# A change to a kernel

A Trainium2 kernel in raw Bass. Each change is traced through the code before it is run; then its result is given, and at the end why.

## The inputs

From the reference program:

~~~python
kernel_name = 'mk_vit_tower_cls_d1_tok_img256_r4_f965d7'
~~~

The reference program's inputs, by name, type and shape:

~~~text
x: float32 [32, 64, 64, 3]
cls_tok: float32 [1, 1, 64]
L0_tok_fc0_w: float32 [3, 32]
L0_tok_fc0_b: float32 [32]
L0_tok_sw0: float32 [32, 32, 20, 20]
L0_tok_cw0: float32 [32, 32]
L0_tok_cb0: float32 [32]
L0_tok_sw1: float32 [32, 32, 20, 20]
L0_tok_cw1: float32 [32, 32]
L0_tok_cb1: float32 [32]
L0_tok_sw2: float32 [32, 32, 20, 20]
L0_tok_cw2: float32 [32, 32]
L0_tok_cb2: float32 [32]
L0_tok_sw3: float32 [32, 32, 20, 20]
L0_tok_cw3: float32 [32, 32]
L0_tok_cb3: float32 [32]
L0_tok_fc1_w: float32 [32, 64]
L0_tok_fc1_b: float32 [64]
L0_tok_fc2_w: float32 [64, 1]
L0_tok_fc2_b: float32 [1]
L0_attn_w_qkv: float32 [64, 192]
L0_attn_b_qkv: float32 [192]
L0_attn_w_proj: float32 [64, 64]
L0_attn_b_proj: float32 [64]
L0_ffn_gate_w: float32 [64, 64]
L0_ffn_lattice_weights: float32 [64, 64, 64]
L0_ffn_out_w: float32 [64, 64]
L0_ffn_out_b: float32 [64]
L0_ffn_ln_g: float32 [64]
L0_ffn_ln_b: float32 [64]
~~~

## The kernel

This version passes the check below. Parts that the changes do not touch are left out, as marked.

~~~python
from contextlib import ExitStack
import concourse.bass as bass
from concourse import mybir
NIMG, GRID, CH, MODES, LAYERS = 32, 64, 32, 20, 4
FC = 64
RI = 2
B4 = 4
NG = 4
GIMG = B4 * NG
PASSES = NIMG // GIMG
PIX = GRID * GRID
BANK = 512
KYG = MODES // B4
KXD = MODES // B4
MIXB = KYG * KXD
KOUT = RI * MODES
Q = 32
OCT = 8
NOCT = GIMG // OCT
ROUNDS = GIMG // 2
SPW = KYG * KOUT
N_MIX = (MIXB + 3) // 4
SETS = 2
RING = 5
# ... lines 25 to 30 stand in the diff
TABLE = EH0 + 4 * Q
TOK = GRID + 1
HEADS, HD = 8, 8
EXPERTS, TOPK = 64, 6
RADIUS = 32
EPS = 1e-5
NT = NIMG * TOK
BC = 4
NC = NIMG // BC
CT = BC * TOK
NZ = 5
ZT = NT // NZ
VH = HD + 1
LW = EXPERTS + 2
SENTINEL = -3.0e38
LB = 8
# ... lines 47 to 63 left out
    def __init__(self, sem, per_turn, unit=1, credit=0):
        self.sem, self.stride, self.unit, self.credit = sem, per_turn * unit, unit, credit
class Steps:
    def __init__(self, eng):
        self.eng, self.turn = eng, 0
    def wait(self, count, done):
        value = self.turn * count.stride + done * count.unit + count.credit
        if value > 0:
            self.eng.wait_ge(count.sem, value)
    def wait_both(self, count, done, other, other_done):
        self.wait(count, done)
        self.wait(other, other_done)
    def next(self):
        self.turn += 1
def vit_kernel(nc, coords_w, coords_c, expand0, fc0_t, tables, spec_w, fc1_w, fc1_b, fc2_w, fc2_b,
# ... lines 79 to 82 left out
    with ctx:
        def sb(name, shape, dt=F32):
            return ctx.enter_context(nc.sbuf_tensor(name, shape, dt))
        def sem(name):
            return ctx.enter_context(nc.semaphore(name))
        X = sb("X", [128, NG, B4, 4, 4, GRID])
        XC = sb("XC", [128, GIMG, 2, GRID])
        WORK = sb("WORK", [128, 2 * 5120])
        SPEC = sb("SPEC", [128, KYG, MODES, RI * GIMG])
        SW = sb("SW", [128, RING, B4, MODES * CH])
        MIXED = sb("MIXED", [128, MIXB * 128])
        S0 = sb("S0", [128, NOCT * SPW])
        work, spec_mem = WORK[:], SPEC[:].rearrange("p a b c -> p (a b c)")
# ... lines 96 to 101 stand in the diff
        HO = work[:, 8192:10240].rearrange("p (a b) -> p a b", a=4)
        DW = sb("DW", [128, 2, 2 * Q])
        EW = sb("EW", [128, 3 * GRID])
        ident = sb("ident", [128, 128])
        TABLES = sb("TABLES", [128, LAYERS, TABLE])
        E0 = sb("E0", [128, OCT, 128])
        F0 = sb("F0", [CH, OCT, Q])
        W0 = sb("W0", [128, OCT, CH])
        W1 = sb("W1", [128, FC])
        B1 = sb("B1", [128, 1])
        W2 = sb("W2", [128, CH])
        B2 = sb("B2", [128, 1])
        WQKV, WP = sb("WQKV", [GRID, 3 * GRID]), sb("WP", [GRID, GRID])
        BQK, BV, BP = sb("BQK", [GRID, 2]), sb("BV", [TOK, GRID]), sb("BP", [TOK, GRID])
        GATE, WO, OB = sb("GATE", [GRID, EXPERTS]), sb("WO", [128, GRID]), sb("OB", [TOK, GRID])
        LNG, LNB = sb("LNG", [TOK, GRID]), sb("LNB", [TOK, GRID])
        HM = sb("HM", [GRID, HEADS])
        OUTSIDE = sb("OUTSIDE", [TOK, TOK])
        BAND4 = sb("BAND4", [TOK, 4 * TOK])
        T1 = work[:, 0:5120].rearrange("p (s a b) -> p s a b", s=2, a=KOUT)
        TR = work[:, 5120:10240].rearrange("p (r a b c) -> p r a b c", r=2, a=B4, b=MODES)
        PSALL = ctx.enter_context(nc.psum_tensor("PSALL", [128, 8, BANK], F32))
        PS = [PSALL[:, i, :] for i in range(8)]
# ... lines 125 to 131 stand in the diff
        mix_full, mix_ready = Count(sem("mix_full"), N_MIX), Count(sem("mix_ready"), N_MIX)
        piece_used = Count(sem("weights_piece_used"), KYG, credit=KYG - 1)
        piece_in = [Count(sem(f"weights_piece_loaded{i}"), SLOT.count(i), unit=64) for i in range(RING)]
        stored = [Count(sem(f"spectrum_stored{i}"), 1, unit=16 * (b - a)) for i, (a, b) in enumerate(PARTS)]
        loaded_first = [Count(sem(f"first_modes_loaded{i}"), 1, unit=64) for i in range(len(PARTS))]
        loaded = [None] + [Count(sem(f"modes_loaded{g}"), 1, unit=64) for g in range(1, NG)]
        ih_full, g_ready = Count(sem("inverse_rows_full"), 2 * NG), Count(sem("inverse_rows_ready"), 4 * NG, credit=4)
        x_full, x_ready = Count(sem("x_full"), 4 * NG, credit=16), Count(sem("x_ready"), 4 * NG, credit=16)
        c0_full, z0_ready = Count(sem("coords_columns_full"), 1), Count(sem("coords_rows_on_partitions"), NOCT)
        s0_full, s0_ready = Count(sem("coords_spectrum_full"), 1), Count(sem("coords_spectrum_ready"), 1)
        w0_full, w0_ready = Count(sem("fc0_pointwise_full"), 1), Count(sem("fc0_pointwise_ready"), 1)
        xw_in, xc_in = Count(sem("coords_pixels_loaded"), 1, unit=16), Count(sem("coords_loaded"), 1, unit=16)
        fc1_full, fc1_ready = Count(sem("fc1_full"), NF), Count(sem("fc1_ready"), NF)
        fc2_full, fc2_ready = Count(sem("fc2_full"), GIMG), Count(sem("fc2_ready"), GIMG)
        ho_out = Count(sem("hidden_stored"), NG, unit=128)
# ... lines 147 to 216 left out
        SPR = [PSALL[:, 2 * i:2 * i + 2, 0:4 * TOK] for i in range(2)]
        PTP = PSALL[:, 4:6, 0:4 * TOK]
        def tail_sync(sp):
            sp.dma_start(H[1:TOK, NIMG - B4:], hidden_tokens[:, NIMG - B4:]).then_inc(last_h_in, 16)
            sp.dma_start(WE, w_expert).then_inc(we_in, 16)
            for k in range(LK):
                a = slice(k * LB, (k + 1) * LB)
                if k < LK - 1:
                    sp.wait_ge(out_ready, k + 1)
                else:
                    sp.wait_ge(last_ready, 1)
                sp.dma_start(out.rearrange("b t d -> t b d")[:, a], TMP[:, a]).then_inc(out_stored, 16)
            sp.wait_ge(out_stored, 16 * LK)
        def tail_tensor(pe):
            pe.wait_ge(tail_w, 16 * TAIL_LOADS)
            def transposes(c, src, width, dst, full):
                for i in range(BC):
                    m = pe.transpose(dst[0:width, i * TOK:(i + 1) * TOK], src(c * BC + i), ident[0:TOK, 0:TOK])
                m.then_inc(full, 1)
            def qkv(c):
# ... lines 237 to 240 left out
                pe.matmul(PS[2][0:GRID, 0:CT], WQKV[:, 0:GRID], x, start=True, stop=True).then_inc(q_full, 1)
                if c:
                    pe.wait_ge(k_ready, c)
                pe.matmul(PS[3][0:GRID, 0:CT], WQKV[:, GRID:2 * GRID], x, start=True, stop=True).then_inc(k_full, 1)
                if c:
                    pe.wait_ge(v_ready, c)
                for i in range(BC):
                    b = c * BC + i
                    m = pe.matmul(PS[4][0:TOK, i * GRID:(i + 1) * GRID], YT[0:GRID, b * TOK:(b + 1) * TOK],
                                  WQKV[:, 2 * GRID:3 * GRID], start=True, stop=True)
                m.then_inc(v_full, 1)
            def outside_sums(c):
# ... lines 253 to 255 left out
                pe.matmul(PS[5 + c % 2][0:TOK, 0:BC * GRID].rearrange("p (b h e) -> p b h e", b=BC, h=HEADS), OUTSIDE[:],
                          V[:, c * BC:(c + 1) * BC, :, 0:HD], start=True, stop=True).then_inc(nv_full, 1)
            for c in range(NC + 2):
                if c < NC:
# ... lines 260 to 262 left out
                    transposes(c, lambda b: Y[:, b, 0, :], GRID, PS[c % 2], yt_full)
# ... lines 264 to 267 left out
            def scores(b):
# ... lines 269 to 277 left out
                if b == 0:
                    pe.wait_ge(keys_zeroed, 1)
                    pe.wait_ge(probs_zeroed, 1)
                    for i in range(10):
                        pe.matmul(SPR[0][:, 0, :], ident[:], KMZ[:, 0, 0:4, 0:TOK], start=True, stop=True)
# ... lines 283 to 289 left out
            def turn_probs(b):
# ... lines 291 to 293 left out
                for h in range(HEADS):
                    m = pe.transpose(PTP[0:TOK, h // 4, h % 4 * TOK:(h % 4 + 1) * TOK], PR[:, b % 4, h, :],
                                     ident[0:TOK, 0:TOK])
                m.then_inc(pt_full, 1)
            def values(b):
# ... lines 299 to 301 left out
                for h in range(HEADS):
                    at, v = (b % BC * HEADS + h) * VH, (b * HEADS + h) * VH
                    m = pe.matmul(PS[6][0:TOK, at:at + HEADS * VH], PTZ[:, b % 2, h, :], VZ[:, v:v + HEADS * VH],
                                  start=True, stop=True)
                m.then_inc(o_full, 1)
            def turn_attended(c):
# ... lines 308 to 310 left out
                transposes(c, lambda b: O[:, b, :], GRID, PS[7], ot_full)
            def project(c):
                pe.wait_ge(ot_ready, c + 1)
                for i in range(BC):
                    m = pe.matmul(PS[7][0:TOK, i * GRID:(i + 1) * GRID], OT[:, c % 2, i * TOK:(i + 1) * TOK], WP[:],
# ... lines 316 to 328 left out
            for c in range(NC + 1):
                if c < NC:
# ... lines 331 to 333 left out
                    transposes(c, lambda b: Y[:, b].rearrange("p t d -> p (t d)"), 128, PS[c % 2], yt_full)
                if c:
# ... lines 336 to 338 left out
                    for i in range(BC):
                        b = (c - 1) * BC + i
                        m = pe.matmul(PS[2 + (c - 1) % 2][0:TOK, i * EXPERTS:(i + 1) * EXPERTS],
                                      YT[0:GRID, b * TOK:(b + 1) * TOK], GATE[:], start=True, stop=True)
                    m.then_inc(lg_full, 1)
            for c in range(NC):
# ... lines 345 to 347 left out
                transposes(c, lambda b: SC2[:, b].rearrange("p t e -> p (t e)"), 2 * EXPERTS, PS[6 + c % 2], st_full)
# ... lines 349 to 353 left out
            def broadcast(n):
# ... lines 355 to 361 left out
                pe.matmul(PS[n % 4][:, 0:ZT], SEL[:, ep, :], SHM[:, z * ZT:(z + 1) * ZT], start=True, stop=False)
                pe.matmul(PS[n % 4][:, 0:ZT], SEL[:, ep, :], SLOZ[:, z * ZT:(z + 1) * ZT],
                          start=False, stop=True).then_inc(bc_full, 1)
            def expert_products(n):
# ... lines 366 to 369 left out
                for i in range(2):
                    m = pe.matmul(PS[4 + z % 2][64 * i:64 * i + GRID, 0:ZT], WE[:, ep + i, :], ZX[:, (n + i) % ZR, :],
                                  start=(ep == 0), stop=(ep == PAIRS - 2), tile_position=(0, 64 * i), skip_group_check=True)
                m.then_inc(zx_used, 1)
            def output_projection(c):
# ... lines 375 to 379 left out
                for i in range(BC):
                    b = c * BC + i
                    m = pe.matmul(PS[6 + c % 2][0:TOK, i * GRID:(i + 1) * GRID], LT[:, b * TOK:(b + 1) * TOK], WO[:],
# ... lines 383 to 394 left out
        def tail_scalar(act):
            act.wait_ge(ho_out.sem, (PASSES * NG - 1) * ho_out.stride // NG)
# ... lines 397 to 399 left out
            def feature_rows(c, rows, done):
                act.wait_ge(yt_full, done + c + 1)
                nc.scalar.copy(YT[0:rows, c * CT:(c + 1) * CT], PS[c % 2][0:rows, 0:CT]).then_inc(yt_ready, 1)
# ... lines 403 to 411 left out
            for c in range(NC):
# ... lines 413 to 415 left out
                nc.scalar.activation(QT[:, c * CT:(c + 1) * CT], PS[2][0:GRID, 0:CT], ACT.Identity, bias=BQK[:, 0:1]
                                     ).then_inc(q_ready, 1)
                act.wait_ge(k_full, c + 1)
                nc.scalar.activation(KT[:, c * CT:(c + 1) * CT], PS[3][0:GRID, 0:CT], ACT.Identity, bias=BQK[:, 1:2]
# ... lines 420 to 429 left out
            for i in range(LN_STEP + LK * LB):
# ... lines 431 to 442 left out
                if i >= LAG and i - LAG < NIMG:
# ... lines 444 to 447 left out
                    nc.scalar.copy(PT[:, b % 2].rearrange("p (a h) t -> p a (h t)", a=2), PTP[0:TOK]).then_inc(pt_ready, 1)
# ... lines 449 to 456 left out
            for c in range(NC + 1):
                if c < NC:
                    feature_rows(c, 128, NC)
                if c:
                    a = slice((c - 1) * BC, c * BC)
                    act.wait_ge(lg_full, c)
                    nc.scalar.copy(LG[:, a, 0:EXPERTS],
                                   PS[2 + (c - 1) % 2][0:TOK, 0:BC * EXPERTS].rearrange("p (b e) -> p b e", b=BC)
# ... lines 465 to 467 left out
            def high_part(c):
                act.wait_ge(st_full, c + 1)
                nc.scalar.copy(SHM[:, c * CT:(c + 1) * CT], PS[6 + c % 2][:, 0:CT]).then_inc(high_ready, 1)
# ... lines 471 to 473 left out
            for c in range(NC):
# ... lines 475 to 477 left out
                nc.scalar.copy(SLO[:, c * CT:(c + 1) * CT], REST[0:EXPERTS, c * CT:(c + 1) * CT]).then_inc(lo_copied, 1)
            for z in range(NZ):
# ... lines 480 to 482 left out
                nc.scalar.copy(LT[:, z * ZT:(z + 1) * ZT], PS[4 + z % 2][:, 0:ZT]).then_inc(lt_ready, 1)
            deviation(2, LK - 1)
        def outside_sums_out(act, c):
            act.wait_ge(nv_full, c + 1)
            nc.scalar.copy(NV[:, c * BC:(c + 1) * BC, :], PS[5 + c % 2][0:TOK, 0:BC * GRID].rearrange("p (b d) -> p b d", b=BC)
                           ).then_inc(nv_ready, 1)
        def turn_out(act, c):
            act.wait_ge(ot_full, c + 1)
            nc.scalar.copy(OT[:, c % 2, :], PS[7][0:GRID, 0:CT]).then_inc(ot_ready, 1)
        def tail_pool(pool):
# ... lines 493 to 508 left out
            for i in range(LN_STEP + LK * LB):
# ... lines 510 to 514 left out
                if i < 2 * SELECTED:
                    r, e = 64 * (i // SELECTED), i % SELECTED * 8
                    pool.wait_ge(sub_ready, i + 1)
                    nc.gpsimd.tensor_copy(SEL[r:r + EXPERTS].rearrange("p a n -> p (a n)").rearrange("p (e n) -> p e n", e=EXPERTS)[:, e:e + 8],
                                          ident[r:r + EXPERTS, r + e:r + e + 8].unsqueeze(2).broadcast_to([EXPERTS, 8, GRID])
# ... lines 520 to 550 left out
        def tail_vector(dve):
# ... lines 552 to 586 left out
            for c in range(NC):
                heads = lambda x: x.rearrange("p b (h e) -> p b h e", h=HEADS)
                dve.wait_ge(v_full, c + 1)
                nc.vector.tensor_tensor(V[:, c * BC:(c + 1) * BC, :, 0:HD],
                                        heads(PS[4][0:TOK, 0:BC * GRID].rearrange("p (b d) -> p b d", b=BC)),
                                        heads(rows(BV[:], BC)), ALU.add).then_inc(v_ready, 1)
            def attended(c):
                a = slice(c * BC, (c + 1) * BC)
                heads = lambda x: x.rearrange("p b (h e) -> p (b h) e", h=HEADS)
                sums = PS[6][0:TOK, 0:BC * HEADS * VH].rearrange("p (n e) -> p n e", e=VH)
# ... lines 597 to 603 left out
            def residual(c):
# ... lines 605 to 608 left out
                nc.vector.tensor_tensor(H[:, a, :], PS[7][0:TOK, 0:BC * GRID].rearrange("p (b d) -> p b d", b=BC),
                                        H[:, a, :], ALU.add).then_inc(pj_ready, 1)
            for i in range(LN_STEP + LK * LB + 3):
# ... lines 612 to 624 left out
                if i >= LN_STEP:
# ... lines 626 to 645 left out
                    if k and step in (1, 2):
                        at = slice((k - 1) * LB + (step - 1) * BC, (k - 1) * LB + step * BC)
                        dve.wait_ge(inverse_ready, k)
                        nc.vector.tensor_tensor(Y[:, at], TMP[:, at].unsqueeze(2).broadcast_to([TOK, BC, 2, GRID]),
                                                st[:, 3, at].unsqueeze(2).unsqueeze(3).broadcast_to([TOK, BC, 2, GRID]), ALU.mult
# ... lines 651 to 675 left out
            def high_and_middle(k):
                for c in range(k * LB // BC, (k + 1) * LB // BC):
                    t = slice(c * CT, (c + 1) * CT)
                    dve.wait_ge(high_ready, c + 1)
                    nc.vector.tensor_tensor(REST[:, t], PS[6 + c % 2][:, 0:CT], SHM[:, t], ALU.subtract).then_inc(rest_ready, 1)
# ... lines 681 to 690 left out
            def add_projection(c):
# ... lines 692 to 695 left out
                nc.vector.tensor_tensor(F[:, a, :], PS[6 + c % 2][0:TOK, 0:BC * GRID].rearrange("p (b d) -> p b d", b=BC),
# ... lines 697 to 703 left out
            for n in range(NZ * PAIRS):
# ... lines 705 to 708 left out
                nc.vector.tensor_tensor(ZX[:, n % ZR, :], PS[n % 4][:, 0:ZT], YT[:, z * ZT:(z + 1) * ZT], ALU.mult
# ... lines 710 to 714 left out
                if n in FINISH_AT:
                    finish_last(FINISH_AT.index(n))
            for c in range(len(ADD_AT), NC):
                add_projection(c)
            centre_last(LK - 1)
            finish_last(LK - 1)
            a = slice(NIMG - LB, NIMG)
            dve.wait_ge(ln_ready, LK)
            link(nc.vector.tensor_tensor(TMP[:, a], TMP[:, a], rows(LNG[:], LB), ALU.mult))
            nc.vector.tensor_tensor(TMP[:, a], TMP[:, a], H[:, a], ALU.add).then_inc(last_ready, 1)
        block = ctx.enter_context(nc.Block())
# ... lines 726 to 732 stand in the diff
                sp.dma_start(dst[:], src).then_inc(first_consts, 16)
            for dst, src in [(E0, expand0), (F0, fc0_t), (EW, idft_w), (ident, ident_in),
                             (W1, fc1_w), (B1, fc1_b), (W2, fc2_w), (B2, fc2_b)]:
                sp.dma_start(dst[:], src).then_inc(consts, 16)
            sp.wait_ge(ring_zeroed, 1)
            turn, passes = Steps(sp), Steps(sp)
            def load_piece(kyg, layer):
                slot = SLOT[kyg]
                if slot in SLOT[:kyg]:
                    turn.wait(piece_used, SLOT.index(slot) + 1)
                else:
                    turn.wait(piece_used, -SLOT[::-1].index(slot))
                for j in range(B4):
                    r = 64 * (j // 2) + j % 2
                    sp.dma_start(pieces[slot][r:64 * (j // 2) + 64:2, j, :],
                                 spec_w[layer, kyg, j]
                                 ).then_inc(piece_in[slot].sem, 16)
            modes = spec_scr.rearrange("k r b (y o) -> (k r) y b o", o=2 * CH)
            def load_modes(n, ky, count):
                for b in range(B4):
# ... lines 753 to 760 stand in the diff
                    turn.wait(mix_ready, -(-(d + 1) * KXD // 4))
                    sp.dma_start(
                        spec_scr.rearrange("(x q) r b (y n) -> (q r b) x y n", q=B4, y=KYG)[:, :, d],
                        MIXED[:, d * MODES * CH:(d + 1) * MODES * CH].rearrange("p (x n) -> p x n", x=KXD)
                    ).then_inc(stored[int(d >= PARTS[1][0])].sem, 16)
                for i, (a, b) in enumerate(PARTS):
                    turn.wait(stored[i], 1)
                    load_modes(0, slice(2 * a, 2 * b), loaded_first[i])
                for n in range(1, NG):
# ... lines 770 to 784 stand in the diff
                        for q in range(2):
                            sp.dma_start(
                                hid_scr[p, n].rearrange("b (j q d n) -> q d j b n", j=2, q=2, d=4)[q, d],
                                HO[Q * d:Q * d + 2, :, 256 * q:256 * q + 256]).then_inc(ho_out.sem, 16)
                passes.next()
            sp.wait_ge(ho_out.sem, PASSES * NG * 128)
            tail_sync(sp)
        @block.tensor
        def _(pe):
            pe.sem_inc(piece_used.sem, piece_used.credit)
            pe.sem_inc(x_full.sem, x_full.credit)
# ... lines 796 to 809 stand in the diff
                cols.wait(xp_ready, 2 * r + 2)
                if r == 0:
# ... lines 812 to 822 stand in the diff
                r = k // 2
                cols.wait(z_ready, k + 1)
                if k % 2 == 0:
                    if r < 2:
# ... lines 827 to 833 stand in the diff
                columns(0)
                for r in range(ROUNDS):
                    rows(l, 2 * r)
# ... lines 837 to 865 stand in the diff
                    if blk == 0:
                        turn.wait(sp_ready, ROUNDS)
                    if kxd == 0:
                        turn.wait(piece_in[SLOT[kyg]], SLOT[:kyg + 1].count(SLOT[kyg]))
                    if blk % 4 == 0 and job >= 2:
                        turn.wait(mix_ready, job - 1)
                    for q in range(B4):
                        c = (4 * kxd + q) * CH
                        m = pe.matmul(mix_bank[job % 2][32 * q:32 * q + RI * GIMG, (blk % 4) * 128:(blk % 4 + 1) * 128],
                                      SPEC[:, kyg, 4 * kxd + q, :], pieces[SLOT[kyg]][:, :, c:c + CH],
                                      start=True, stop=True, tile_position=(0, 32 * q))
                    if kxd == KXD - 1:
                        m.then_inc(piece_used.sem, 1)
                    if blk % 4 == 3 or blk == MIXB - 1:
                        if kxd == KXD - 1:
                            m = pe.matmul(mix_bank[job % 2][32 * q:32 * q + RI * GIMG, (blk % 4) * 128:(blk % 4 + 1) * 128],
                                          SPEC[:, kyg, 4 * kxd + q, :], pieces[SLOT[kyg]][:, :, c:c + CH],
                                          start=True, stop=True, tile_position=(0, 32 * q))
                        m.then_inc(mix_full.sem, 1)
            def inverse_rows(l, n, y):
# ... lines 886 to 891 left out
                if n or y:
                    turn.wait(g_ready, 4 * n + 2 * y)
                for a, b in ((0, 8), (8, MODES // 2)):
                    for z in range(2):
                        for x in range(2):
                            m = pe.matmul(PSALL[64 * z:64 * z + 64, 4 + 2 * x + a // 8, 0:(b - a) * 2 * CH],
                                          TABLES[64 * x:64 * x + 64, l, EH0 + 64 * z:EH0 + 64 * z + 64],
                                          MODE[64 * x:64 * x + 64, n % 2, a:b, y, :],
                                          start=True, stop=True, tile_position=(64 * x, 64 * z))
                m.then_inc(ih_full.sem, 1)
            def pointwise(l, n, t):
                for half in range(2):
                    if n or t:
                        turn.wait(x_ready, 2 * (2 * n + t) - 1 + half)
                    elif l == 0:
                        passes.wait(xc_in, 1)
                    for z in range(2):
                        p, bank = 2 * z + half, PS[2 * half + z]
                        row = slice(Q * p, Q * p + Q)
                        for q in range(4):
                            col = slice(Q * q, Q * q + Q)
                            if l == 0:
                                pe.matmul(bank[col, :], W0[row, SETS * q + t, :],
                                          XC[row, n * B4:(n + 1) * B4].rearrange("p b c w -> p (b c w)"),
                                          start=True, stop=True, skip_group_check=True, tile_position=(Q * p, Q * q))
                            else:
                                pe.matmul(bank[col, :], TABLES[row, l, 0:CH],
                                          X[row, n, :, q, 2 * t:2 * t + 2, :].rearrange("p b c w -> p b (c w)"),
                                          start=True, stop=True, skip_group_check=True, tile_position=(Q * p, Q * q))
            def image_columns(n, t, p, b):
                for c in range(2):
                    h = 4 * (2 * p + t)
                    for z in range(2):
                        m = pe.matmul(PS[2 * p + z][:, 2 * b * GRID:(2 * b + 2) * GRID],
# ... lines 926 to 929 left out
            def first_columns(l):
                for y in range(2):
                    for x in range(2):
                        turn.wait(g_ready, 2 * y + x + 1)
                        for p in range(2):
                            m = image_columns(0, 0, p, 2 * x + y)
                            if y and x:
                                m.then_inc(x_full.sem, 1)
                        if y == 0 and x == 0:
                            inverse_rows(l, 0, 1)
            def inverse_columns(n, t):
                for p in range(2):
                    for y in range(2):
                        for x in range(2):
                            if t == 0 and p == 0:
                                turn.wait(g_ready, 4 * n + 2 * y + x + 1)
                            m = image_columns(n, t, p, 2 * x + y)
                    m.then_inc(x_full.sem, 1)
# ... lines 948 to 957 stand in the diff
                keep_busy(7)
# ... lines 959 to 964 stand in the diff
                            inverse_columns(n, t)
                        else:
# ... lines 967 to 977 stand in the diff
                turn.wait(g_ready, 0)
# ... lines 979 to 1012 stand in the diff
                    turn.wait(mix_full, j + 1)
                    if j == 0:
                        turn.wait_both(stored[0], 0, stored[1], 0)
                    w = min(BANK, MIXB * 128 - j * BANK)
                    nc.scalar.copy(MIXED[:, j * BANK:j * BANK + w].rearrange("p (n o v) -> p n v o", o=CH, v=2),
                                   mix_bank[j % 2][:, 0:w].rearrange("p (n v o) -> p n v o", o=CH, v=2)).then_inc(mix_ready.sem, 1)
            def activated(l, n, t, p):
                turn.wait(x_full, 4 * n + 2 * t + p + 1)
                nc.scalar.activation(
# ... lines 1022 to 1050 stand in the diff
        def _(dve):
            for i in range(8):
                z = nc.vector.memset(PS[i], 0.0)
# ... lines 1054 to 1060 stand in the diff
                    turn.wait(x_full, 12 - 4 * NG)
                turn.wait(x_ready, 4 * (n + 1) - 4 * NG)
                if k >= 4:
# ... lines 1064 to 1073 stand in the diff
                    if n >= 2 and y == 0:
                        turn.wait(x_full, 4 * (n - 1))
                nc.vector.transpose(G[:, n % 2, 2 * x + y].rearrange("p h o v -> p o h v"),
                                    PSALL[:, 4 + 2 * x:6 + 2 * x, :].rearrange("p k (h o v) -> p (k h) o v", o=CH, v=2)
# ... lines 1078 to 1090 stand in the diff
                        cols.wait(c_full, r + 1)
# ... lines 1092 to 1098 stand in the diff
                for n in range(NG):
# ... lines 1100 to 1105 stand in the diff
                for l in range(1, LAYERS):
# ... lines 1107 to 1115 stand in the diff
                passes.wait(ho_out, NG)
                passes.next()
            tail_vector(dve)
        @block.gpsimd
        def _(pool):
            nc.gpsimd.memset(SW[:], 0.0).then_inc(ring_zeroed, 1)
            pool.wait_ge(ring_zeroed, 1)
            for dst, src in [(WQKV, w_qkv), (BQK, b_qk), (BV, b_v), (WP, w_proj), (BP, b_proj), (GATE, gate_w),
                             (WO, out_w), (OB, out_b), (LNG, ln_g), (LNB, ln_b), (HM, head_mask),
                             (OUTSIDE, outside), (BAND4, band4)]:
                pool.dma_start(dst[:], src).then_inc(tail_w, 16)
            tail_pool(pool)
def row_of(layer, p, q, c):
    return 16 * p + 4 * q + c if layer % 2 else 4 * p + 16 * q + c
def constants():
# ... lines 1131 to 1136 left out
    dft_w = np.zeros((4, Q, 2, RI, Q))
    for h in range(2):
        dft_w[:, :, h, 0, 0:MODES], dft_w[:, :, h, 1, 0:MODES] = cos[Q * h:Q * h + Q], -sin[Q * h:Q * h + Q]
    dft_h = np.zeros((RI, GRID, MODES, RI))
    dft_h[0, :, :, 0], dft_h[1, :, :, 0] = cos, sin
    dft_h[0, :, :, 1], dft_h[1, :, :, 1] = -sin, cos
    idft_h = np.zeros((MODES, RI, GRID, RI))
# ... lines 1144 to 1146 left out
    idft_w = np.zeros((2, RI, Q, GRID))
    idft_w[:, 0, 0:MODES], idft_w[:, 1, 0:MODES] = twice * cos.T, -twice * sin.T
    rows = np.zeros((LAYERS, 128, KOUT + 4 * Q), f)
    for l in range(LAYERS):
        forward = [row_of(l, p, 2 * half + q, c) for half in range(2) for p in range(4) for q in range(2) for c in range(4)]
        forward = np.array(forward).reshape(2, Q)
        inverse = [row_of(l, 2 * half + p, q, 2 * t + c)
                   for half in range(2) for p in range(2) for t in range(SETS) for q in range(4) for c in range(2)]
        inverse = np.array(inverse).reshape(2, Q)
        rows[l, :, 0:KOUT] = dft_h[:, forward].transpose(1, 0, 2, 3, 4).reshape(128, KOUT)
        back = idft_h[:, :, inverse].transpose(0, 1, 2, 4, 3).reshape(KOUT, 4 * Q)
        rows[l, 0:KOUT, KOUT:], rows[l, 64:64 + KOUT, KOUT:] = back, back
    band = (np.abs(np.subtract.outer(np.arange(TOK), np.arange(TOK))) <= RADIUS).astype(f)
    return {
        "dft_w": dft_w.reshape(128, 2, 2 * Q).astype(f), "rows": rows,
        "head_mask": np.kron(np.eye(HEADS, dtype=f), np.ones((HD, 1), f)),
        "outside": 1 - band, "band4": np.tile(band * f(HD ** -0.5), (1, 4)),
        "idft_w": np.pad(idft_w.reshape(128, GRID), ((0, 0), (GRID, GRID))).astype(f), "ident": np.eye(128, dtype=f),
    }
def layout(inputs):
# ... lines 1167 to 1173 left out
    xc = xa.reshape(PASSES, GIMG, 4, 4, 4, SETS, 2, GRID)
    xa = xa.reshape(PASSES, NOCT, OCT, 4, 4, 4, 2, 2, 2, Q)
    d["coords_w"] = xa.transpose(0, 5, 9, 1, 8, 4, 6, 2, 3, 7).reshape(PASSES, 128, NOCT * 1024)
    d["coords_c"] = xc.transpose(0, 4, 3, 5, 2, 1, 6, 7).reshape(PASSES, 128, GIMG * 128)
    fc0 = np.concatenate([tok["fc0_w"], tok["fc0_b"][None]], 0)
    f0 = np.zeros((CH, OCT, OCT, 4), np.float32)
    e0 = np.zeros((4, OCT, 4, OCT, 4, CH), np.float32)
    for i in range(OCT):
# ... lines 1182 to 1184 left out
    d["fc0_t"] = f0.reshape(CH, OCT, Q)
    e0 = e0.reshape(2, 2, OCT, 4, OCT, 2, 2, CH).transpose(0, 2, 3, 1, 4, 5, 7, 6)
    d["expand0"] = e0.reshape(128, OCT, 128)
    table = np.zeros((128, LAYERS, TABLE), np.float32)
    for l in range(LAYERS):
        table[:, l, 0:CH], table[:, l, BIAS] = np.tile(tok[f"cw{l}"].T, (4, 1)), np.tile(tok[f"cb{l}"], 4)
        table[:, l, DH0:] = rows[l]
    d["tables"] = table
    sw = np.stack([tok[f"sw{i}"] for i in range(LAYERS)])
    sw = sw.reshape(LAYERS, CH, CH, MODES, KYG, B4)
    d["spec_w"] = sw.transpose(0, 4, 5, 1, 3, 2).reshape(LAYERS, KYG, B4, CH, MODES * CH)
    d["fc1_w"] = np.tile(tok["fc1_w"], (B4, 1))
    d["fc1_b"] = np.tile(tok["fc1_b"], 2)[:, None]
    w2 = np.zeros((128, CH), np.float32)
# ... lines 1199 to 1212 left out
INS = ["coords_w", "coords_c", "expand0", "fc0_t", "tables", "spec_w", "fc1_w", "fc1_b", "fc2_w", "fc2_b",
       "w_qkv", "b_qk", "b_v", "w_proj", "b_proj", "gate_w", "w_expert", "out_w", "out_b", "ln_g", "ln_b", "cls_rows",
       "head_mask", "outside", "band4", "dft_w", "idft_w", "ident"]
def program(nc, arrays):
    args = [nc.dram_tensor(f"in_{n}", arrays[n].shape, F32, kind="ExternalInput").ap() for n in INS]
    args.append(nc.dram_tensor("spec_scr", (MODES, RI, GIMG, MODES * CH), F32).ap())
    args.append(nc.dram_tensor("hid_scr", (PASSES, NG, B4, PIX), F32).ap())
# ... lines 1220 to 1229 left out
~~~

## The check

Each version is built for the chip and then run in the instruction-level simulator with its race detector on. The run must end, and the outputs must be finite and agree with the reference within bounds. A version can fail by a data race, a semaphore race, a deadlock, NaN or inf, wrong values, a read of memory that it has not written, or a refusal by the build. The simulator fills memory that was never written with NaN and refuses most reads of bytes that still belong to an earlier tile.

## Change 1, to the kernel above

~~~diff
--- before.py
+++ after.py
@@ -25,6 +25,7 @@
 SLOT = [0, 1, 2, 3, 4]
 PARTS = [(0, 3), (3, KYG)]
 FB = 4
+EXPAND_AT = 4
 BIAS = CH
 DH0 = CH + 1
 EH0 = DH0 + KOUT
@@ -96,6 +97,8 @@
         pieces = [SW[:, i] for i in range(RING)]
         XP = work[:, 0:4096].rearrange("p (s h u c v) -> p s h u c v", s=4, h=2, c=CH, v=2)
         Z = work[:, 4096:8192].rearrange("p (s y c v) -> p s y c v", s=4, c=CH, v=2)
+        COORDS = work[:, 8192:10240].rearrange("p (s h u c v) -> p s h u c v", s=NOCT, h=2, c=CH, v=2)
+        ZC = work[:, 0:2048].rearrange("p (s y c v) -> p s y c v", s=NOCT, c=CH, v=2)
         G = work[:, 0:8192].rearrange("p (s b h o v) -> p s b h o v", s=2, b=B4, o=CH, v=2)
         MODE = spec_mem[:, 0:2 * MODES * 2 * CH].rearrange("p (s k y o) -> p s k y o", s=2, y=2, o=2 * CH)
         FH = work[:, 4096:8192].rearrange("p (r n) -> p r n", n=BANK)
@@ -125,7 +128,7 @@
         w_bank, spec_bank, mix_bank = PS[0:4], PS[4:6], PS[6:8]
         first_consts, consts = sem("columns_dft_loaded"), sem("consts_loaded")
         psum_zeroed, ring_zeroed = sem("psum_zeroed"), sem("weights_ring_zeroed")
-        NF = GIMG * FB
+        NF = GIMG * FB // 2
         xp_ready, c_full = Count(sem("pixels_on_partitions"), GIMG), Count(sem("columns_full"), ROUNDS)
         z_ready = Count(sem("rows_on_partitions"), GIMG)
         sp_full, sp_ready = Count(sem("sp_full"), ROUNDS), Count(sem("sp_ready"), ROUNDS)
@@ -726,7 +729,7 @@
         @block.sync
         def _(sp):
             def load_coords(p):
-                sp.dma_start(XP[:, 0:NOCT].rearrange("p s h u c v -> p (s h u c v)"), coords_w[p]).then_inc(xw_in.sem, 16)
+                sp.dma_start(COORDS.rearrange("p s h u c v -> p (s h u c v)"), coords_w[p]).then_inc(xw_in.sem, 16)
                 sp.dma_start(XC[:].rearrange("p b c w -> p (b c w)"), coords_c[p]).then_inc(xc_in.sem, 16)
             load_coords(0)
             for dst, src in [(DW, dft_w), (TABLES, tables)]:
@@ -753,8 +756,6 @@
                     r = 64 * (b // 2)
                     sp.dma_start(MODE[r:r + KOUT, n % 2, ky, b % 2, :], modes[:, ky, n * B4 + b]).then_inc(count.sem, 16)
             def layer(p, l):
-                for kyg in range(RING):
-                    load_piece(kyg, l)
                 for d in range(KYG):
                     if RING + d < KYG:
                         load_piece(RING + d, l)
@@ -770,15 +771,19 @@
                     if n >= 2:
                         turn.wait(ih_full, 2 * (n - 1))
                     load_modes(n, slice(0, MODES // 2), loaded[n])
+            def load_pieces(l):
+                for kyg in range(RING):
+                    load_piece(kyg, l)
+            load_pieces(0)
             for p in range(PASSES):
-                layer(p, 0)
-                turn.next()
-                for l in range(1, LAYERS):
+                for l in range(LAYERS):
                     layer(p, l)
+                    if l == LAYERS - 1 and p + 1 < PASSES:
+                        turn.wait(ih_full, 6)
+                        load_coords(p + 1)
                     turn.next()
-                if p + 1 < PASSES:
-                    turn.wait(x_full, 0)
-                    load_coords(p + 1)
+                    if l + 1 < LAYERS or p + 1 < PASSES:
+                        load_pieces((l + 1) % LAYERS)
                 for n in range(NG):
                     passes.wait(fc2_ready, B4 * (n + 1))
                     for d in range(4):
@@ -796,14 +801,14 @@
             pe.wait_ge(psum_zeroed, 1)
             pe.wait_ge(first_consts, 32)
             pe.wait_ge(consts, 16 * CONST_LOADS)
-            turn, cols, passes = Steps(pe), Steps(pe), Steps(pe)
-            def dft_columns(s):
+            turn, cols, passes, firsts = Steps(pe), Steps(pe), Steps(pe), Steps(pe)
+            def dft_columns(banks, pixels):
                 for i in range(2):
                     for h in range(2):
                         for j in range(2):
                             for p in range(4):
-                                m = pe.matmul(w_bank[p][64 * j:64 * j + 64, 256 * i:256 * i + 256], DW[Q * p:Q * p + Q, h, :],
-                                              XP[Q * p:Q * p + Q, s + i, h, 4 * j:4 * j + 4].rearrange("p u c v -> p c u v"),
+                                m = pe.matmul(banks[p][64 * j:64 * j + 64, 256 * i:256 * i + 256], DW[Q * p:Q * p + Q, h, :],
+                                              pixels[Q * p:Q * p + Q, i, h, 4 * j:4 * j + 4].rearrange("p u c v -> p c u v"),
                                               start=(h == 0), stop=(h == 1), skip_group_check=True, tile_position=(Q * p, 64 * j))
                 return m
             def columns(r):
@@ -812,11 +817,12 @@
                     turn.wait(x_ready, 0)
                 else:
                     cols.wait(z_ready, 2 * r)
-                dft_columns(2 * r % 4).then_inc(c_full.sem, 1)
-            def dft_rows(l, bank, at, s):
+                s = 2 * r % 4
+                dft_columns(w_bank, XP[:, s:s + 2]).then_inc(c_full.sem, 1)
+            def dft_rows(l, bank, at, z):
                 for kyg in range(KYG):
                     m = pe.matmul(bank[:, at + kyg * KOUT:at + kyg * KOUT + 128],
-                                  Z[:, s, 2 * kyg:2 * kyg + 2].rearrange("p y c v -> p (y c v)"), TABLES[:, l, DH0:DH0 + 128],
+                                  z[:, 2 * kyg:2 * kyg + 2].rearrange("p y c v -> p (y c v)"), TABLES[:, l, DH0:DH0 + 128],
                                   start=True, stop=True)
                 return m
             def rows(l, k):
@@ -827,7 +833,7 @@
                         turn.wait(g_ready, 0)
                     else:
                         turn.wait(sp_ready, r - 1)
-                m = dft_rows(l, spec_bank[r % 2], k % 2 * SPW, k % 4)
+                m = dft_rows(l, spec_bank[r % 2], k % 2 * SPW, Z[:, k % 4])
                 if k % 2:
                     m.then_inc(sp_full.sem, 1)
             def forward(l):
@@ -837,29 +843,32 @@
                     if r + 1 < ROUNDS:
                         columns(r + 1)
                     rows(l, 2 * r + 1)
-            def forward_first():
-                passes.wait(xw_in, 1)
-                turn.wait(x_ready, 0)
-                dft_columns(0).then_inc(c0_full.sem, 1)
-                turn.wait(g_ready, 0)
+            def first_columns_dft():
+                firsts.wait(xw_in, 1)
+                dft_columns(PS[4:8], COORDS).then_inc(c0_full.sem, 1)
+            def first_pointwise():
                 for i in range(OCT):
                     for p in range(4):
-                        m = pe.matmul(mix_bank[0][Q * p:Q * p + Q, i * CH:(i + 1) * CH], F0[:, i, :], TABLES[0:CH, 0, 0:CH],
+                        m = pe.matmul(PS[3][Q * p:Q * p + Q, i * CH:(i + 1) * CH], F0[:, i, :], TABLES[0:CH, 0, 0:CH],
                                       start=True, stop=True, tile_position=(0, Q * p))
                 m.then_inc(w0_full.sem, 1)
-                for s in range(NOCT):
-                    passes.wait(z0_ready, s + 1)
-                    m = dft_rows(0, spec_bank[0], s * SPW, s)
-                m.then_inc(s0_full.sem, 1)
-                passes.wait(s0_ready, 1)
-                for r in range(ROUNDS):
-                    if r >= 2:
-                        turn.wait(sp_ready, r - 1)
-                    for i in range(2 * r, 2 * r + 2):
-                        m = pe.matmul(spec_bank[r % 2][:, i % 2 * SPW:(i % 2 + 1) * SPW], E0[:, i % OCT, :],
-                                      S0[:, i // OCT * SPW:(i // OCT + 1) * SPW], start=True, stop=True)
-                    m.then_inc(sp_full.sem, 1)
-                passes.wait(w0_ready, 1)
+            def first_rows(s):
+                firsts.wait(z0_ready, s + 1)
+                m = dft_rows(0, PS[2], s * SPW, ZC[:, s])
+                if s == NOCT - 1:
+                    m.then_inc(s0_full.sem, 1)
+            def first_expand(r):
+                if r == 0:
+                    firsts.wait(s0_ready, 1)
+                    firsts.wait(w0_ready, 1)
+                if r >= 2:
+                    turn.wait(sp_ready, r - 1)
+                for i in range(2 * r, 2 * r + 2):
+                    m = pe.matmul(PS[2 + r % 2][:, i % 2 * SPW:(i % 2 + 1) * SPW], E0[:, i % OCT, :],
+                                  S0[:, i // OCT * SPW:(i // OCT + 1) * SPW], start=True, stop=True)
+                m.then_inc(sp_full.sem, 1)
+                if r == ROUNDS - 1:
+                    firsts.next()
             def mix():
                 for blk in range(MIXB):
                     kyg, kxd, job = blk // KXD, blk % KXD, blk // 4
@@ -948,10 +957,8 @@
             def keep_busy(count):
                 for i in range(count):
                     pe.matmul(spec_bank[0][:, :], ident[:], work[:, 4096:4096 + BANK], start=True, stop=True)
-            def layer(l):
-                if l == 0:
-                    forward_first()
-                else:
+            def layer(p, l):
+                if l:
                     forward(l)
                 mix()
                 pointwise(l, 0, 0)
@@ -959,6 +966,8 @@
                 inverse_rows(l, 0, 0)
                 for n in range(NG):
                     for t in range(SETS):
+                        if n == NG - 1 and t and l == LAYERS - 1 and p + 1 < PASSES:
+                            first_columns_dft()
                         if n or t:
                             pointwise(l, n, t)
                         if n or t:
@@ -967,11 +976,17 @@
                             first_columns(l)
                         if n + 1 < NG:
                             inverse_rows(l, n + 1, t)
+            first_columns_dft()
+            first_pointwise()
+            for s in range(NOCT):
+                first_rows(s)
+            for r in range(ROUNDS):
+                first_expand(r)
             for p in range(PASSES):
-                layer(0)
+                layer(p, 0)
                 turn.next()
                 for l in range(1, LAYERS):
-                    layer(l)
+                    layer(p, l)
                     turn.next()
                     cols.next()
                 turn.wait(x_ready, 0)
@@ -979,34 +994,44 @@
                 for m0 in range(GIMG + 1):
                     if m0 < GIMG:
                         for d in range(4):
-                            k = FB * m0 + d
-                            if k >= 4:
-                                passes.wait(fc1_ready, k - 3)
+                            k = 2 * m0 + d // 2
+                            if d == 0 and m0 == 0 and p + 1 < PASSES:
+                                firsts.wait(z0_ready, NOCT)
+                            if d % 2 == 0 and k >= 2:
+                                passes.wait(fc1_ready, k - 1)
                             for j in range(2):
                                 m = pe.matmul(PS[4 + d][FC * j:FC * (j + 1), :], W1[Q * d:Q * d + Q, :],
                                               X[Q * d:Q * d + Q, m0 // B4, m0 % B4, 2 * j:2 * j + 2].rearrange("p q c w -> p (q c w)"),
                                               start=True, stop=True, tile_position=(Q * d, FC * j))
-                            m.then_inc(fc1_full.sem, 1)
+                            if d % 2:
+                                m.then_inc(fc1_full.sem, 1)
                     if m0:
                         if m0 >= 3:
                             passes.wait(fc2_ready, m0 - 2)
-                        passes.wait(fc1_ready, FB * m0)
+                        passes.wait(fc1_ready, 2 * m0)
                         for i in range(FB):
                             m = pe.matmul(PS[(m0 - 1) % 2][32 * i:32 * i + 32, :], W2[:], FH[:, (m0 - 1) % 2 * FB + i, :],
                                           start=True, stop=True, tile_position=(0, 32 * i))
                         m.then_inc(fc2_full.sem, 1)
+                    if p + 1 < PASSES:
+                        if m0 == 0:
+                            first_pointwise()
+                        if m0 in (1, 2):
+                            first_rows(m0 - 1)
+                        if EXPAND_AT <= m0 < EXPAND_AT + ROUNDS:
+                            first_expand(m0 - EXPAND_AT)
                 passes.wait(fc2_ready, GIMG)
                 passes.next()
             tail_tensor(pe)
         @block.scalar
         def _(act):
             act.sem_inc(x_ready.sem, x_ready.credit)
-            turn, passes = Steps(act), Steps(act)
-            def spectrum(r):
+            turn, passes, firsts = Steps(act), Steps(act), Steps(act)
+            def spectrum(r, banks):
                 turn.wait(sp_full, r + 1)
                 nc.scalar.copy(
                     SPEC[:].rearrange("p k x (r b) -> p (k x) r b", r=RI)[:, :, :, 2 * r:2 * r + 2].rearrange("p n r b -> p b n r"),
-                    spec_bank[r % 2][:, 0:2 * SPW].rearrange("p (b n r) -> p b n r", b=2, r=RI)
+                    banks[r % 2][:, 0:2 * SPW].rearrange("p (b n r) -> p b n r", b=2, r=RI)
                 ).then_inc(sp_ready.sem, 1)
             def mixed():
                 for j in range(N_MIX):
@@ -1022,29 +1047,40 @@
                     X[:, n].rearrange("p b (z d) c w -> p d z b (c w)", z=2)[:, p, :, :, 2 * t * GRID:2 * (t + 1) * GRID],
                     PSALL[:, 2 * p:2 * p + 2, :].rearrange("p z (b n) -> p z b n", b=B4),
                     ACT.Gelu, bias=TABLES[:, l, BIAS:BIAS + 1]).then_inc(x_ready.sem, 1)
-            def layer(l):
-                if l == 0:
-                    passes.wait(s0_full, 1)
-                    nc.scalar.copy(S0[:], spec_bank[0][:, 0:NOCT * SPW]).then_inc(s0_ready.sem, 1)
-                for r in range(ROUNDS):
-                    spectrum(r)
+            def first_spectrum():
+                firsts.wait(s0_full, 1)
+                nc.scalar.copy(S0[:], PS[2][:, 0:NOCT * SPW]).then_inc(s0_ready.sem, 1)
+                firsts.next()
+            def layer(p, l):
+                if l:
+                    for r in range(ROUNDS):
+                        spectrum(r, spec_bank)
                 mixed()
                 for n in range(NG):
                     for t in range(SETS):
-                        for p in range(2):
-                            activated(l, n, t, p)
+                        for d in range(2):
+                            activated(l, n, t, d)
+            first_spectrum()
+            for r in range(ROUNDS):
+                spectrum(r, PS[2:4])
             for p in range(PASSES):
-                layer(0)
-                turn.next()
-                for l in range(1, LAYERS):
-                    layer(l)
+                for l in range(LAYERS):
+                    layer(p, l)
                     turn.next()
-                for k in range(NF):
-                    passes.wait(fc1_full, k + 1)
-                    if k >= 2 * FB and k % FB == 0:
-                        passes.wait(fc2_full, k // FB - 1)
-                    nc.scalar.activation(FH[:, k % (2 * FB), :], PS[4 + k % 4][:, :], ACT.Gelu, bias=B1[:, 0:1]
-                                         ).then_inc(fc1_ready.sem, 1)
+                for m in range(GIMG):
+                    for e in range(2):
+                        k = 2 * m + e
+                        passes.wait(fc1_full, k + 1)
+                        if m >= 2 and e == 0:
+                            passes.wait(fc2_full, m - 1)
+                        s = k % 4 * 2
+                        nc.scalar.activation(FH[:, s:s + 2, :], PSALL[:, 4 + 2 * e:6 + 2 * e, :], ACT.Gelu, bias=B1[:, 0:1]
+                                             ).then_inc(fc1_ready.sem, 1)
+                    if p + 1 < PASSES:
+                        if m == 2:
+                            first_spectrum()
+                        if EXPAND_AT <= m < EXPAND_AT + ROUNDS:
+                            spectrum(m - EXPAND_AT, PS[2:4])
                 passes.next()
             tail_scalar(act)
         @block.vector
@@ -1054,7 +1090,7 @@
             z.then_inc(psum_zeroed, 1)
             dve.sem_inc(g_ready.sem, g_ready.credit)
             dve.wait_ge(first_consts, 32)
-            turn, cols, passes = Steps(dve), Steps(dve), Steps(dve)
+            turn, cols, passes, firsts = Steps(dve), Steps(dve), Steps(dve), Steps(dve)
             def pixels_onto_partitions(k):
                 n, b = k // B4, k % B4
                 if k == 0:
@@ -1064,10 +1100,18 @@
                     cols.wait(c_full, (k - 4) // 2 + 1)
                 nc.vector.transpose(XP[:, k % 4].rearrange("p h u c v -> p (h u) v c"),
                                     X[:, n, b].rearrange("p q c (h w) -> p h (q c) w", h=2)).then_inc(xp_ready.sem, 1)
-            def rows_onto_partitions(b, s):
+            def rows_onto_partitions(z, bank, b):
                 return nc.vector.transpose(
-                    Z[:, s].rearrange("p y c v -> p c y v"),
-                    PSALL[:, 0:4, 256 * b:256 * b + 256].rearrange("p k (c g) -> p c k g", c=CH))
+                    z.rearrange("p y c v -> p c y v"),
+                    PSALL[:, bank:bank + 4, 256 * b:256 * b + 256].rearrange("p k (c g) -> p c k g", c=CH))
+            def first_rows_onto_partitions():
+                firsts.wait(c0_full, 1)
+                for s in range(NOCT):
+                    rows_onto_partitions(ZC[:, s], 4, s).then_inc(z0_ready.sem, 1)
+            def first_weights():
+                firsts.wait(w0_full, 1)
+                nc.vector.tensor_copy(W0[:].rearrange("p a b -> p (a b)"), PS[3][:, 0:OCT * CH]).then_inc(w0_ready.sem, 1)
+                firsts.next()
             def inverse_rows_out(n, y, x):
                 if x == 0:
                     turn.wait(ih_full, 2 * n + y + 1)
@@ -1078,13 +1122,7 @@
                                     .rearrange("p h o v -> p o h v")
                                     ).then_inc(g_ready.sem, 1)
             def layer(l):
-                if l == 0:
-                    passes.wait(c0_full, 1)
-                    for s in range(NOCT):
-                        rows_onto_partitions(s, s).then_inc(z0_ready.sem, 1)
-                    passes.wait(w0_full, 1)
-                    nc.vector.tensor_copy(W0[:].rearrange("p a b -> p (a b)"), mix_bank[0][:, 0:OCT * CH]).then_inc(w0_ready.sem, 1)
-                else:
+                if l:
                     for k in range(4):
                         pixels_onto_partitions(k)
                     for r in range(ROUNDS):
@@ -1092,7 +1130,7 @@
                         if r >= 2:
                             turn.wait(sp_full, r - 1)
                         for i in range(2):
-                            rows_onto_partitions(i, (2 * r + i) % 4).then_inc(z_ready.sem, 1)
+                            rows_onto_partitions(Z[:, (2 * r + i) % 4], 0, i).then_inc(z_ready.sem, 1)
                         if 2 * r + 4 < GIMG:
                             pixels_onto_partitions(2 * r + 4)
                             pixels_onto_partitions(2 * r + 5)
@@ -1100,6 +1138,8 @@
                     for y in range(2):
                         for x in range(2):
                             inverse_rows_out(n, y, x)
+            first_rows_onto_partitions()
+            first_weights()
             for p in range(PASSES):
                 layer(0)
                 turn.next()
@@ -1107,9 +1147,13 @@
                     layer(l)
                     turn.next()
                     cols.next()
+                if p + 1 < PASSES:
+                    first_rows_onto_partitions()
                 for m in range(GIMG):
                     if m % 4 == 0 and m:
                         passes.wait(ho_out, m // 4)
+                    if m == 1 and p + 1 < PASSES:
+                        first_weights()
                     passes.wait(fc2_full, m + 1)
                     nc.vector.tensor_scalar(HO[:, m % 4, :], PS[m % 2], B2[:, 0:1], None, ALU.add
                                             ).then_inc(fc2_ready.sem, 1)
~~~

### Trace

1. Hunks in order.
- `EXPAND_AT = 4`.
- New views: `COORDS` = WORK 8192:10240 and `ZC` = WORK 0:2048.
- `NF` becomes GIMG*FB//2 = 32.
- `load_coords` now targets COORDS.
- SP loads weight pieces before each layer, and loads the next coords after `ih_full` 6 in layer 3.
- `dft_columns` and `dft_rows` take banks and views.
- `forward_first` is split into `first_columns_dft` (PS[4:8]), `first_pointwise` (PS[3]), `first_rows` (PS[2]) and `first_expand` (PS[2], PS[3]).
- These run before pass 0, and for pass 1 inside the last layer and the fc loop of pass 0. They use new `firsts` counters on PE, ACT and DVE.
- fc1 is paired: one activation covers two banks.
- DVE gains `first_rows_onto_partitions` and `first_weights`.

2. Sizes: `NOCT` = 2 and `PASSES` = 2. COORDS is 2*2*8*32*2 = 2048 columns (h=2, u inferred 8, c=32, v=2), and 8192+2048 = 10240 fits WORK. ZC is 2*1024 columns (y=16). No new allocation is made, so space is unchanged.

3. Does COORDS collide with HO, which is the same 8192:10240? The only mid-run load is for pass 1, in layer 3 of pass 0, before any HO write. DVE writes HO after `first_rows_onto_partitions`, which does `firsts.wait(c0_full, 1)`. That increment sits on the last matmul that reads COORDS, and the PSUM page says matmuls complete in program order. XC is reloaded at the same point, its readers being layer 0 only, long before `ih_full` 6 of layer 3. Closed.

4. May `first_columns_dft` write PS[4:8] at n=3, t=1, while DVE still drains inverse rows from those banks? At n=3, t=0, `inverse_columns` waited `g_ready` 4*3+2*1+1+1 = 16 of the layer, so all four transposes of n=3 are done. Next, fc1 writes PS[4] at m0 = 0 only after `firsts.wait(z0_ready, NOCT)`, so DVE has read both octets. Both directions are ordered.

5. ZC 0:2048 lies in G slot 0. G slot 0 was last read by image columns of n=2, issued before `first_columns_dft` on PE; n=3 uses slot 1 at 4096:8192. The DVE write waits c0_full, hence follows those reads. In pass 1 layer 0, G slot 0 is rewritten after `ih_full`, which follows `first_rows` on PE. Closed.

6. PS[3] and PS[2] in the fc loop of pass 0.
- `turn.wait(x_ready, 0)` precedes the loop, so activations from banks 0 to 3 are done.
- `first_pointwise` writes PS[3] at m0=0; DVE copies it at m=1 and increments `w0_ready`.
- `first_rows` fills PS[2] at m0=1 and 2; ACT copies it to S0 at m=2.
- `first_expand(0)` at m0=4 waits s0_ready and w0_ready.
- From r=2 it waits `sp_ready` r-1, supplied by ACT at m = 4 + r-2.
- The last round is r=7 at m0=11, within 16.

Both sides have advanced `turn` by then, so the counts belong to pass 1 layer 0. fc2 uses PS[0] and PS[1] only. No collision and no cycle.

7. fc1 pairs: k = 2*m0 + d//2. At m0=1, k=2 waits `fc1_ready` 1 before rewriting PS[4] and PS[5], and k=3 waits 2 before PS[6] and PS[7]. FH slots are s = k%4*2, that is 0,2,4,6. fc2 of image m0-1 reads (m0-1)%2*4 .. +3 after fc1_ready 2*m0. ACT waits `fc2_full` m-1 before reuse at m>=2. Last: m0=16 waits 32 = NF. The counts agree.

8. Weight pieces: the five slots are loaded for layer 0, then after each `turn.next()` for the following layer. `load_piece` waits `piece_used` with the new turn, as before, only earlier in SP order. After the final layer nothing is loaded. SP blocks only on mix matmuls that PE has already passed or will reach with pieces already loaded.

9. Moving the coords and Z views removes earlier writes. Which reader relied on them? Previously, layer 0 wrote `Z[:, s]` for s = 0, 1, that is WORK 4096:6144, before its mix. Now those transposes go to `ZC`, WORK 0:2048, and the coords go to 8192:10240.
The unchanged helper reads elsewhere: `pe.matmul(spec_bank[0][:, :], ident[:], work[:, 4096:4096 + BANK], ...)`, WORK 4096:4608. `keep_busy(7)` is called in `layer` after `pointwise(l, 0, 0)`, outside the `if l:` block, so it also runs for p=0, l=0.

10. Who can have written 4096:4608 by then?
- Z and the XP/Z path run only for l>=1.
- FH is written only in the fc loop.
- G slot 1 (4096:8192) is written by `inverse_rows_out` with n=1, which needs `ih_full` from `inverse_rows(l, 1, ...)`, issued after keep_busy.
- G slot 0 covers 0:4096 only.
- DVE's printed opening memsets PS; Pool memsets SW; the printed SP loads go to COORDS, XC, constants, pieces and `MODE`, which lies in SPEC.
- T1 and TR are aliases, with no printed writer.

Line 886-891 and tail setup are left out, but PE has no SBUF write port, and tail work over WORK would come after the passes. No printed line writes these bytes before the seven matmuls.

11. Is the result consumed? `inverse_rows` then overwrites PS[4] in full (8*64 = 512 columns, start=True), so the output values need not change. The read itself still happens on every schedule, of bytes filled with NaN and never written.

12. Weighing: the pipelined overlaps of steps 3 to 8 close through c0_full, z0_ready, g_ready, s0_ready and sp_ready. The one fault is certain: in pass 0 layer 0 the warm-up matmuls should read WORK 4096:4608 before any write to it. The forecast is a read of unwritten memory.

Verdict before the run: it reads memory that it has not written, or goes out of bounds (chance of passing: 12 in 100).

### Result

The version read memory that it had not written, or went out of bounds.

~~~text
RuntimeError: Attempt to read data for sbuf tensor WORK (id: 8) accessed memory that's uninitialized
~~~

## Trying a fix

Step 9 found this fault and step 10 found no writer. The uninitialized read of sbuf tensor WORK in the message fits `keep_busy(7)` in pass 0, layer 0, at columns 4096:4608, after the change moved layer 0's transposes to `ZC`. The repair gives it columns written in every layer: 0:512.

~~~diff
--- before.py
+++ after.py
@@ -957,5 +957,5 @@
             def keep_busy(count):
                 for i in range(count):
-                    pe.matmul(spec_bank[0][:, :], ident[:], work[:, 4096:4096 + BANK], start=True, stop=True)
+                    pe.matmul(spec_bank[0][:, :], ident[:], work[:, 0:BANK], start=True, stop=True)
             def layer(p, l):
                 if l:
~~~

Columns 0:512 hold `ZC` slot 0 in layer 0 and `XP` slot 0 in later layers. PE has already waited on `z0_ready` or `xp_ready` for them. DVE next writes them as `G` slot 0 only after `ih_full` from `inverse_rows(l, 0, 0)`, issued after `keep_busy(7)`, so the read adds no race. The remaining risk is a second fault in the overlap of the two passes, which the early stop hid; the printed counts there agree. Chance of passing: 87 in 100.

The patched version passed the check.

The passing run confirms that `keep_busy` was the reader and that no second fault lay behind it in this check; the patched version was not run on a chip. The patch cures the unwritten read by giving the matmuls columns that hold data. It adds no wait, gives up no overlap and keeps every hunk of the change. No other printed line calls `keep_busy`, so no other place needs mending.

## Why change 1 failed

The rule is the checker's: the SBUF reads of a plain matmul like these must find written bytes, even when its result is discarded. In the passing kernel layer 0 wrote its coordinate rows to `Z[:, s]`, and PE waited on `z0_ready` before its mix, so the filler matmuls read data.

On a chip the stray values should do no harm (not run): `inverse_rows(l, 0, 0)` rewrites all 512 columns of bank 4 on all 128 partitions with `start=True`, and the PSUM page says that such a matmul overwrites. The patch should therefore leave the outputs on a chip as they were: it makes the discarded read legal for the check.

The trace in hindsight. The forecast was right. Step 9 decided it by asking which reader relied on the moved `Z` write, and step 10 by listing the printed writers of the helper's source columns. Recounted and found to hold: the last expand round falls at m0 = 11, and the last fc1 wait is 32.

Step 10's remark that tail work "would come after the passes" rests on left-out lines; `tail_pool` is called right after the Pool loads, and its body is partly unprinted. The result settles that nothing had written all the bytes read. The overlaps closed in steps 3 to 8 are supported by the patched version, which differs from the failing one only in the helper's source columns.

To carry over. When a change moves a buffer view to other columns, list every remaining reader of the old columns, including filler matmuls whose results are discarded, and check that something still writes them before the first trip.
